# Graph network layers: GIN, APPNP, max convolutions, Chebyshev filters with attention

A Trainium2 kernel in raw Bass, and a series of changes to it. Each change is traced through the code, then its result is given.

The kernel walks edges in 49 groups and nodes in 98 tiles of 512 rows, seven slots per trip, giving 7 edge trips and 14 node trips. Pool gathers and scatters rows by index, the tensor engine transposes and multiplies into PSUM, the scalar and vector engines evacuate and do arithmetic, and SP moves dense tiles and stores tables. Most working buffers are slices carved from one SBUF tensor, `big`, and are reused from phase to phase. Semaphores order the engines: per-slot DMA counts (`ld`, `st`, `wr`, `put`) are compared with running bases from tables such as `WR`, and compute counts such as `done` and `used` are raised by the producing instruction. Barriers, with a drain on each engine, separate the phases.

## The inputs

The reference program's inputs, by name, type and shape:

~~~text
x: float32 [50000, 96]
src: int32 [25000]
dst: int32 [25000]
edge_attr_32: float32 [25000, 32]
L0_gnn_W1: float32 [96, 96]
L0_gnn_b1: float32 [96]
L0_gnn_W2: float32 [96, 96]
L0_gnn_b2: float32 [96]
L2_gnn_W1_msg: float32 [96, 96]
L2_gnn_W1_edge: float32 [32, 96]
L2_gnn_W1_root: float32 [96, 96]
L2_gnn_b1: float32 [96]
L2_gnn_W2_msg: float32 [96, 96]
L2_gnn_W2_edge: float32 [32, 96]
L2_gnn_W2_root: float32 [96, 96]
L2_gnn_b2: float32 [96]
L3_gnn_w2: float32 [2, 96, 96]
L3_gnn_b2: float32 [96]
L3_gnn_w3: float32 [3, 96, 96]
L3_gnn_b3: float32 [96]
L3_gnn_w4: float32 [4, 96, 96]
L3_gnn_b4: float32 [96]
L3_gnn_attn_w: float32 [288, 3]
L3_gnn_attn_b: float32 [3]
L3_gnn_fus_w: float32 [288, 96]
L3_gnn_fus_b: float32 [96]
L3_gnn_bn_gamma: float32 [96]
L3_gnn_bn_beta: float32 [96]
~~~

## The kernel

This version passes the check below. Parts that the changes do not touch are left out, as marked.

~~~python
import concourse.bass as bass
from concourse import mybir
from contextlib import ExitStack
F32 = mybir.dt.float32
F16 = mybir.dt.float16
BF16 = mybir.dt.bfloat16
I32 = mybir.dt.int32
U8 = mybir.dt.uint8
ALU = mybir.AluOpType
ACT = mybir.ActivationFunctionType
AX = mybir.AxisListType
N, E, C, DE = 50000, 25000, 96, 32
P = 128
Q = 4
GRP = P * Q
GROUPS = -(-E // GRP)
TILES = -(-N // GRP)
EP, NP = GROUPS * GRP, TILES * GRP
R = 7
GI, TI = GROUPS // R, TILES // R
assert GI * R == GROUPS and TI * R == TILES
QC = Q * C
TW = 100
HOPS = 16
ALPHA = 0.1
KEEP = 1.0 - ALPHA
EPS = 1e-5
BIG = 3.0e38
FAR = 1 << 17
IDX = GROUPS * Q
def build(nc, t):
    ctx = ExitStack()
    with ctx:
        sb = lambda n, s, d=F32: ctx.enter_context(nc.sbuf_tensor(n, s, d))
        pb = lambda n: ctx.enter_context(nc.psum_tensor(n, [P, 512], F32))
        sem = lambda n: ctx.enter_context(nc.semaphore(n))
        dram = lambda n, s: nc.dram_tensor(n, s, F32, kind="Internal").ap()
# ... lines 38 to 62 left out
        G = sb("G", [P, R, Q * TW])
# ... lines 64 to 69 left out
        state, g0 = big[:, 0, :], big[:, 1, :]
        def carve(at, cols, parts=P):
            flat = big[:, :, :].rearrange("p a n -> p (a n)")
            assert at + cols <= 2 * IDX * C
            return flat[0:parts, at:at + cols]
        ps = ctx.enter_context(nc.psum_tensor("ps", [P, 8, 512], F32))
# ... lines 76 to 96 left out
        def ge(eng, s, v):
            if isinstance(v, int) and v <= 0:
                return
            eng.wait_ge(s, v)
        class Chain:
            def __init__(self, eng, name, at=0):
                self.eng, self.s, self.at, self.n = eng, chain_s[name], at, 0
            def step(self, ins):
                ins.then_inc(self.s, 1)
                self.n += 1
                self.eng.wait_ge(self.s, self.at + self.n)
        chain_at = {"dve": 0, "act": 0, "pool": 0}
        def straight(eng, name):
            return Chain(eng, name, chain_at[name])
        def end_straight(ch, name):
            chain_at[name] += ch.n
        def loop(eng, n, body, name=None, steps=0, first=True):
            at = chain_at[name] if name else 0
            def once(i):
                ch = Chain(eng, name, at + steps * i) if name else None
                body(i, ch)
                assert ch is None or ch.n == steps, (ch.n, steps)
# ... lines 119 to 128 left out
        def barrier(eng, name):
            k = barriers["n"].get(name, 0) + 1
            barriers["n"][name] = k
            eng.drain().then_inc(bar, 1)
            eng.wait_ge(bar, 5 * k)
        S3, GAP3 = [0, 1, 0, 1, 0, 1, 2], [3, 3, 2, 2, 2, 2, 7]
        S2, GAP2 = [0, 1, 0, 1, 0, 1, 0], [1, 3, 2, 2, 2, 2, 2]
        def rows(tab, i, j, base=0, w=None):
            part = tab[bass.ds(i * (R * GRP) + (j * GRP + base), GRP), :]
            if w is not None:
                part = part[:, w[0]:w[1]]
            return part.rearrange("(p q) c -> p q c", p=P)
        def at(i, j, w, n=None, off=0):
            return bass.ds(i * (R * w) + (j * w + off), n or w)
        def v3(ap, w=C):
            return ap.rearrange("p (q c) -> p q c", c=w)
        def spread(ap):
            return ap.unsqueeze(2).to_broadcast([P, Q, C])
        SUM0, DSTS, HOP1, HOP2, HOPL, MAX1, MAX2, CHEB1, CHEB2, CHEB3 = 0, 1, 2, 3, 17, 18, 19, 20, 21, 22
        ROUNDS = (HOPL - HOP2) // 2
        def scans(k):
            return k if isinstance(k, int) and k <= DSTS else k - 1
        SCATTERS = (SUM0, HOPL, MAX1, MAX2, CHEB3)
        TABLES = {k: 0 for k in (SUM0, DSTS, HOPL, MAX1, MAX2, CHEB3)}
        def lagged(i, j, lag):
            if j >= lag:
                return i, j - lag
            return (None, None) if isinstance(i, int) and i == 0 else (i - 1, j - lag + R)
        def pipeline(eng, n, stages, name=None, steps=0, peel=True):
            top = max(lag for lag, _ in stages)
            base = chain_at[name] if name else 0
            per = steps
            def body(i, upto=R, tail=False):
                full = not (isinstance(i, int) and i == 0) and not tail
                ch = None
                if name:
                    start = base if isinstance(i, int) and i == 0 else base + (firstn["n"] + (i - 1) * per if not tail else firstn["n"] + (n - 1) * per)
                    ch = Chain(eng, name, start)
                for j in range(upto):
                    for lag, f in stages:
                        if tail and j >= lag:
                            continue
                        a, b = lagged(i, j, lag)
                        if a is not None:
                            f(a, b, ch)
                return ch
            firstn = {"n": 0}
            ch = body(0)
            if ch:
                firstn["n"] = ch.n
            if n > 1:
                with eng.Fori(1, n) as i:
                    ch = body(i)
                    assert ch is None or ch.n == per, (name, ch.n, per)
            tail = body(n, upto=top, tail=True)
            if name:
                chain_at[name] = base + firstn["n"] + (n - 1) * per + tail.n
        def bases(table):
            out, total = {}, 0
            for phase, per, n in table:
                out[phase] = total
                total += 16 * per * n
            return out, total
        LD, LD_ALL = bases([("keep", 1, GI), ("gin", 2, TI), ("appnp", 2, TI), ("max1", 1, GI), ("conv1", 2, TI),
                            ("max2", 1, GI), ("conv2", 3, TI), ("cheb3", 1, GI), ("attend", 2, TI), ("norm", 2, TI)])
        ST, ST_ALL = bases([("gin", 2, TI), ("appnp", 1, TI), ("conv1", 1, TI), ("conv2", 2, TI), ("attend", 1, TI),
                            ("norm", 1, TI)])
        WR, WR_ALL = bases([("hops", 1, GI * HOPS), ("cheb1", 2, GI), ("cheb2", 2, GI)])
        PUT, PUT_ALL = bases([(k, Q, GI) for k in SCATTERS])
        def ring(start, cols, n=R, parts=P):
            return [carve(start + s * cols, cols, parts) for s in range(n)], start + n * cols
        lay = {}
        edge_f, o = ring(0, 4 * IDX, 1)
        lo_hi = edge_f[0].rearrange("p (k n) -> p k n", k=4)
        onehot, o = ring(o, 2 * (GRP + P) // 2, Q)
        keep_ld, o = ring(o, GRP + 1)
        iota_lo, o = ring(o, GRP // 2, 1)
        iota_hi, o = ring(o, P // 2, 1)
        zeros, o = ring(o, Q * 3 * C, 1)
        node_sc_, o = ring(o, 3 * TILES * Q, 1)
        node_sc = node_sc_[0].rearrange("p (k n) -> p k n", k=3)
        deg, o = ring(o, GRP, 10)
        tri, o = ring(o, P, 1)
        gin0 = o
        w_gin1, o = ring(o, C, 1)
        w_gin2, o = ring(o, C, 1)
# ... lines 215 to 225 left out
        out_sc_, o = ring(o, TILES * Q, 1)
        neg, o = ring(o, EP // 2, 1)
        neg = neg[0].bitcast(BF16)
        w_mix, o = ring(o, C, 2)
# ... lines 230 to 265 left out
        FEATS = [((0, 1), 195), ((0, 1, 2), 99), ((0, 1, 2, 3), 0)]
# ... lines 267 to 278 left out
        KU = {SUM0: 0, HOPL: 1, MAX1: 2, MAX2: 3, CHEB3: 4}
        OUTD = {HOPL: 0, CHEB3: GROUPS}
        nload = {"gin": 2, "conv1": 2, "conv2": 3}
        def cnt(i, j):
            return i * R + j
        block = ctx.enter_context(nc.Block())
        @block.sync
        def _(sp):
            sp.dma_start(src_i[:, :], t["src"].rearrange("(t p q) -> p t q", p=P, q=Q)).then_inc(setup_ld, 16)
            sp.dma_start(dst_i[:, :], t["dst"][1:EP + 1].rearrange("(t p q) -> p t q", p=P, q=Q)).then_inc(setup_ld, 16)
            sp.dma_start(put_i[:, :], t["dst"][2:EP + 2].rearrange("(t p q) -> p t q", p=P, q=Q)).then_inc(setup_ld, 16)
            sp.dma_start(w_gin1[0][0:C, :], t["gin_w1"]).then_inc(setup_ld, 16)
            sp.dma_start(w_gin2[0][0:C, :], t["gin_w2"]).then_inc(setup_ld, 16)
            sp.dma_start(w_gin2[0][C:C + 1, :], t["gin_b2"].rearrange("(o c) -> o c", o=1)).then_inc(setup_ld, 16)
            sp.dma_start(b_gin1[0][0:C, :], t["gin_b1"].rearrange("(c o) -> c o", o=1)).then_inc(setup_ld, 16)
            def load_dst(i, j, ch):
                ge(sp, keeps, cnt(i, j) - R + 1)
                sp.dma_start(keep_ld[j].bitcast(I32)[0:C, :], t["dst"][bass.ds(i * (R * GRP) + j * GRP, GRP + 1)].partition_broadcast(C)).then_inc(ld[j], 16)
# ... lines 297 to 300 left out
            for q in q_tab:
                sp.dma_start(q[EP:EP + GRP, :].rearrange("(p q) c -> p q c", p=P), v3(zeros[0][:, 0:QC])).then_inc(one["zeroed"], 16)
            sp.wait_ge(one["prep_ld"], 16)
            sp.wait_ge(one["zeroed"], 16 * (TILES + 2))
            def dense(ph, loads, stores, per=1):
                def load(i, j, ch):
                    ge(sp, dsem[ph, "used"], per * (cnt(i, j) - R + 1))
                    for dst, src, w in loads:
                        sp.dma_start(v3(dst[j], w), rows(src, i, j)).then_inc(ld[j], 16)
                def store(i, j, ch):
                    ge(sp, dsem[ph, "final"], cnt(i, j) + 1)
                    for src, dst, w in stores:
                        sp.dma_start(rows(dst, i, j), v3(src[j], w)).then_inc(st[j], 16)
                pipeline(sp, TI, [(0, load), (R, store)])
                for j in range(R):
                    sp.wait_ge(st[j], ST[ph] + 16 * len(stores) * TI)
                barrier(sp, "sp")
            dense("gin", [(gin_x, t["x"], C), (gin_z, agg_tab, C)], [(gin_o, hop_tab, C), (gin_a, aug, TW)])
            barrier(sp, "sp")
            def hop_store(k, h, parity):
                def store(i, j):
                    sp.wait_ge(done, h * GROUPS + cnt(i, j) + 1)
                    for n in ((0, 1) if k == HOP1 else (parity,)):
                        sp.dma_start(rows(hop_tab, i, j, NP + n * EP), v3(state[:, at(i, j, QC)])).then_inc(wr[j], 16)
                with sp.Fori(0, GI) as i:
                    for j in range(R):
                        store(i, j)
                for j in range(R):
                    sp.wait_ge(wr[j], h * (16 * GI) + 32 * GI)
                sp.sem_inc(table_written, 1)
            hop_store(HOP1, 0, 0)
            barrier(sp, "sp")
            with sp.Fori(0, ROUNDS) as r:
                hop_store(None, r * 2 + 1, 1)
                hop_store(None, r * 2 + 2, 0)
            barrier(sp, "sp")
            sp.dma_start(out_sc_[0], sc_keep_dram).then_inc(one["prep_ld"], 16)
            for n in range(2):
                sp.dma_start(w_mix[n][0:C, :], t[f"conv{n}_msg"]).then_inc(one["prep_ld"], 16)
                sp.dma_start(w_mix[n][C:P, :], t[f"conv{n}_edge"]).then_inc(one["prep_ld"], 16)
                sp.dma_start(w_root[n][0:C, :], t[f"conv{n}_root"]).then_inc(one["prep_ld"], 16)
                sp.dma_start(w_root[n][C:C + 1, :], t[f"conv{n}_b"].rearrange("(o c) -> o c", o=1)).then_inc(one["prep_ld"], 16)
            dense("appnp", [(d_x, hop_tab, C), (d_z, agg_tab, C)], [(d_o, x2_tab, C)])
            for n, (k, ph) in enumerate(((MAX1, "max1"), (MAX2, "max2"))):
                def load_edges(i, j, ch):
                    ge(sp, mixed, n * GROUPS + cnt(i, j) - GAP3[j] + 1)
                    if n == 0:
                        part = p_tab[bass.ds(i * (2 * R * GRP) + 2 * j * GRP, 2 * GRP), :].rearrange("(p q) c -> p (q c)", p=P)
                        sp.dma_start(part, zeros2[0]).then_inc(one["zeroed"], 16)
                    sp.dma_start(mix_r[S3[j]][C:P, :], t["edge_t"][:, bass.ds(i * (R * GRP) + j * GRP, GRP)]).then_inc(ld[j], 16)
# ... lines 351 to 355 left out
                if n == 0:
                    dense("conv1", [(d_x, x2_tab, C), (d_z, agg_tab, C)], [(d_o, c1_tab, C)])
                else:
                    dense("conv2", [(d_x, c1_tab, C), (d_z, agg_tab, C), (d_w, x2_tab, C)], [(d_o, x3_tab, C), (d_u, u3_tab, C)])
            for n, ph in enumerate(("cheb1", "cheb2")):
                def store_cheb(i, j, ch):
                    sp.wait_ge(done, (HOPS - 1 + n) * GROUPS + cnt(i, j) + 1)
                    sp.dma_start(rows(p_slot, i, j, w=(n * C, n * C + C)), v3(cheb_a[j])).then_inc(wr[j], 16)
                    sp.dma_start(rows(q_tab[n], i, j), v3(cheb_b[j])).then_inc(wr[j], 16)
                with sp.Fori(0, GI) as i:
                    for j in range(R):
                        store_cheb(i, j, None)
                for j in range(R):
                    sp.wait_ge(wr[j], WR[ph] + 32 * GI)
                barrier(sp, "sp")
            def load_p(i, j, ch):
                sp.wait_ge(put[j], PUT[CHEB3] + 64 * i) if not (isinstance(i, int) and i == 0) else None
                sp.dma_start(v3(cheb_p[j], 3 * C)[:, :, 0:2 * C], rows(p_slot, i, j)).then_inc(ld[j], 16)
            pipeline(sp, GI, [(0, load_p)])
            barrier(sp, "sp")
# ... lines 376 to 386 left out
        def _(pl):
# ... lines 388 to 400 left out
                def f(i, j, ch=None):
                    pl.wait_ge(staged, k * GROUPS + cnt(i, j) + 1)
                    pl.sem_inc(pool_turn, 1)
                    for q in range(Q):
                        pl.indirect_dma_start(G[:, j, q * w:q * w + w], None, table,
                                              bass.IndirectOffsetOnAxis(ap=get_st[:, j, q:q + 1], axis=0)).then_inc(got[j], 16)
                return f
            def scatter(k, table, w, src):
                def f(i, j, ch=None):
# ... lines 410 to 418 left out
                    for q in range(Q):
                        pl.indirect_dma_start(table, bass.IndirectOffsetOnAxis(ap=put_st[:, j, q:q + 1], axis=0),
                                              src[j][:, q * w:q * w + w], None, bounds_check=NP - 1, oob_is_err=False).then_inc(put[j], 16)
                return f
            def scatter_pass(k, table, w, to, tw, src):
                pipeline(pl, GI, [(0, gather(k, table, w)), (R, scatter(k, to, tw, src))])
                for j in range(R):
                    pl.wait_ge(put[j], PUT[k] + 64 * GI)
                barrier(pl, "pool")
            def gather_pass(k, table, w):
                f = gather(k, table, w)
                with pl.Fori(0, GI) as i:
                    for j in range(R):
                        f(i, j)
# ... lines 433 to 458 left out
        def _(pe):
# ... lines 460 to 475 left out
                def f(i, j, ch=None):
                    g = scans(k) * GROUPS + cnt(i, j)
                    pe.wait_ge(scanned, g + 1)
                    ge(pe, freed, g - GAP3[j] + 1)
                    for q in range(Q):
                        last = nc.tensor.transpose(pout[S3[j]][:, q * C:q * C + C], sc[0:C, S3[j], q::Q], ident[0:C, 0:C])
                    last.then_inc(tout, 1)
# ... lines 483 to 520 left out
                def f(i, j, ch):
                    pe.wait_ge(dsem[ph, ready], cnt(i, j) + 1)
                    ge(pe, dsem[ph, "used"], cnt(i, j) - GAP2[j] + 1)
                    for q in range(Q):
                        last = nc.tensor.matmul(pmm[S2[j]][:, q * C:q * C + C], lhs[S3[j]][0:C + 1, q * P:(q + 1) * P], weights[0:C + 1, :],
                                                start=True, stop=True)
                    last.then_inc(dsem[ph, "mixed2"], 1)
                return f
            def gin_first(i, j, ch):
                pe.wait_ge(dsem["gin", "copied"], cnt(i, j) + 1)
                ge(pe, dsem["gin", "relued"], cnt(i, j) - GAP3[j] + 1)
                nc.tensor.matmul(pout[S3[j]][0:C, :], w_gin1[0][0:C, :], gin_r[S3[j]][0:C, :],
                                 start=True, stop=True).then_inc(dsem["gin", "mixed1"], 1)
# ... lines 534 to 537 left out
            def scan_pass(k, before=None):
                a, b = turn(k, before=before), turn_back(k)
                with pe.Fori(0, GI) as i:
                    for j in range(R):
                        a(i, j)
                        b(i, j)
# ... lines 544 to 553 left out
                def mix(i, j, ch):
                    g = n * GROUPS + cnt(i, j)
                    pe.wait_ge(moved, GROUPS + g + 1)
                    pe.wait_ge(ld[j], LD[ph] + 16 * (i + 1))
                    ge(pe, scanned, scans(k) * GROUPS + cnt(i, j) - GAP2[j] + 1)
                    nc.tensor.matmul(pmm[S2[j]][0:C, :], w_mix[n], mix_r[S3[j]][:, :], start=True, stop=True).then_inc(mixed, 1)
# ... lines 560 to 568 left out
            for n, (filt, col) in enumerate(FEATS):
                for m, kk in enumerate(filt):
                    rows_out = C + 1 if kk == 0 else C
                    lhs = wh[0][0:C, (filt_at[n] + m) * (C + 1):(filt_at[n] + m) * (C + 1) + rows_out]
                    nc.tensor.matmul(bank[kk][0:rows_out, col:col + C], lhs, fus[0][0:C, n * C:(n + 1) * C],
                                     start=True, stop=True, skip_group_check=True)
            for kk in range(4):
                who = [n for n, (filt, _) in enumerate(FEATS) if kk in filt]
                rows_out = C + 1 if kk == 0 else C
                for x, n in enumerate(who):
                    s0 = (filt_at[n] + kk) * (C + 1)
                    last = nc.tensor.matmul(bank[4 + kk][0:rows_out, 0:3], wh[0][0:C, s0:s0 + rows_out], att[0][0:C, n * 3:n * 3 + 3],
                                            start=(x == 0), stop=(x == len(who) - 1))
            last.then_inc(one["step_pe"], 1)
            barrier(pe, "pe")
            def a_turn(kk):
                def f(i, j, ch):
                    if kk == 0:
                        pe.wait_ge(ld[j], LD["attend"] + 32 * (i + 1))
                    ge(pe, dsem["attend", "copied"], 4 * cnt(i, j) + kk - 1)
                    for q in range(Q):
                        s_ = a_x[j][:, q * C:q * C + C] if kk == 0 else a_p[j][:, q * 3 * C + (kk - 1) * C:q * 3 * C + kk * C]
                        last = nc.tensor.transpose(bank[kk % 2][0:C, q * P:(q + 1) * P], s_, ident[:, :])
                    last.then_inc(dsem["attend", "turned"], 1)
                return f
            def a_mix(i, j, ch):
                pe.wait_ge(one["ones_set"], 3)
                pe.wait_ge(dsem["attend", "copied"], 4 * cnt(i, j) + 4)
                for q in range(Q):
                    ge(pe, dsem["attend", "used"], 4 * cnt(i, j) + q - 3)
                    for kk in range(4):
                        kr = C + 1 if kk == 0 else C
                        last = nc.tensor.matmul(bank[2 + q][:, 0:WIDE[kk]], a_t[S3[j] * 4 + kk][0:kr, q * P:(q + 1) * P], w_feat[kk][0:kr, 0:WIDE[kk]],
                                                start=(kk == 0), stop=(kk == 3), skip_group_check=True)
                    last.then_inc(dsem["attend", "mixed2"], 1)
            def a_back(i, j, ch):
                pe.wait_ge(dsem["attend", "used"], 4 * cnt(i, j) + 4)
                ge(pe, dsem["attend", "final"], cnt(i, j) - GAP2[j] + 1)
                for q in range(Q):
                    last = nc.tensor.transpose(pmm[S2[j]][0:C, q * P:(q + 1) * P], a_h[j][:, q * C:q * C + C], ident[:, :])
                last.then_inc(dsem["attend", "turned2"], 1)
            pipeline(pe, TI, [(0, a_turn(0)), (0, a_turn(1)), (0, a_turn(2)), (0, a_turn(3)), (0, a_mix), (1, a_back)])
            barrier(pe, "pe")
            pe.wait_ge(one["step_dve"], 6)
            for n in range(2):
# ... lines 614 to 618 left out
        def _(act):
            def stage(k, idx):
                def f(i, j, ch=None):
                    ge(act, taken, k * GROUPS + cnt(i, j) - R + 1)
                    nc.scalar.copy(get_st[:, j, :], idx[:, at(i, j, Q)]).then_inc(staged, 1)
                return f
            def finish(k, evacuate=True):
                def f(i, j, ch=None):
                    ge(act, put[j], PUT[k] + 64 * i)
                    nc.scalar.copy(put_st[:, j, :], put_i[:, at(i, j, Q)]).then_inc(put_ready, 1)
                    if evacuate:
                        act.wait_ge(tout, scans(k) * GROUPS + cnt(i, j) + 1)
                        nc.scalar.copy(out_r[:, j, :], pout[S3[j]][:, 0:QC]).then_inc(freed, 1)
                return f
            def stage_pass(k, idx):
                f = stage(k, idx)
                with act.Fori(0, GI) as i:
                    for j in range(R):
                        f(i, j)
            act.wait_ge(one["cleared"], 1)
            with act.Fori(0, TI) as i:
                for j in range(R):
                    act.dma_start(rows(agg_tab, i, j), v3(zeros[0][:, 0:QC])).then_inc(one["zeroed"], 16)
            act.wait_ge(setup_ld, 16 * 7)
            act.wait_ge(one["puts"], 1)
# ... lines 644 to 649 left out
            def copied(ph, dst):
                def f(i, j, ch):
                    act.wait_ge(dsem[ph, "turned"], cnt(i, j) + 1)
                    ge(act, dsem[ph, "mixed1" if ph == "gin" else "mixed2"], cnt(i, j) - GAP3[j] + 1)
                    nc.scalar.copy(dst[S3[j]][0:C, :], pin[S3[j]][0:C, :]).then_inc(dsem[ph, "copied"], 1)
                return f
            def squares(ph, src, sq):
                def f(i, j, ch):
                    act.wait_ge(dsem[ph, "centred"], cnt(i, j) + 1)
                    ge(act, dsem[ph, "reduced"], cnt(i, j) - GAP3[j] + 1)
                    nc.scalar.activation(sq[S3[j]], src[j], ACT.Square).then_inc(dsem[ph, "squared"], 1)
                return f
            def roots(ph, s):
                def f(i, j, ch):
                    act.wait_ge(dsem[ph, "reduced"], cnt(i, j) + 1)
                    nc.scalar.activation(s[j][:, 3 * Q:4 * Q], s[j][:, 2 * Q:3 * Q], ACT.Sqrt, bias=eps_col[:, :], scale=1.0 / C).then_inc(dsem[ph, "rooted"], 1)
                return f
            def gin_relu(i, j, ch):
                act.wait_ge(dsem["gin", "mixed1"], cnt(i, j) + 1)
                ge(act, dsem["gin", "mixed2"], cnt(i, j) - GAP3[j] + 1)
                nc.scalar.activation(gin_h[S3[j]][0:C, :], pout[S3[j]][0:C, :], ACT.Relu, bias=b_gin1[0][0:C, :]).then_inc(dsem["gin", "relued"], 1)
# ... lines 671 to 676 left out
            with act.Fori(0, ROUNDS) as r:
                for h in range(2):
                    act.wait_ge(table_written, r * 2 + (h + 1))
                    stage_pass(r * 2 + (HOP2 + h), hop_i[h])
            act.wait_ge(table_written, HOPS - 1)
            pipeline(act, GI, [(0, stage(HOPL, hop_i[0])), (R, finish(HOPL, evacuate=False))])
            barrier(act, "act")
# ... lines 684 to 699 left out
            def a_copied(kk):
                def f(i, j, ch):
                    act.wait_ge(dsem["attend", "turned"], 4 * cnt(i, j) + kk + 1)
                    ge(act, dsem["attend", "mixed2"], 4 * (cnt(i, j) - GAP3[j] + 1))
                    nc.scalar.copy(a_t[S3[j] * 4 + kk][0:C, :], bank[kk % 2][0:C, :]).then_inc(dsem["attend", "copied"], 1)
                return f
            def a_exp(i, j, ch):
                act.wait_ge(dsem["attend", "topped"], cnt(i, j) + 1)
                nc.scalar.activation(a_s[j][:, Q:4 * Q], a_s[j][:, Q:4 * Q], ACT.Exp).then_inc(dsem["attend", "raised"], 1)
# ... lines 709 to 716 left out
        def _(dve):
            V = nc.vector
# ... lines 719 to 741 left out
            def keep_flags(i, j, ch):
                dve.wait_ge(ld[j], LD["keep"] + 16 * (i + 1))
                row = keep_ld[j].bitcast(I32)
                V.tensor_tensor(keep[0:C, at(i, j, GRP)], row[0:C, 1:GRP + 1], row[0:C, 0:GRP], ALU.is_equal).then_inc(keeps, 1)
            def onehots(i, j, ch):
                ge(dve, one["histed"], cnt(i, j))
# ... lines 748 to 773 left out
            D = [d[0:TILES, :] for d in deg]
# ... lines 775 to 803 left out
            def centre(ph, y, s, ch, j, sem_):
                ch.step(V.tensor_reduce(s[j][:, 0:Q], v3(y[j]), AX.X, ALU.add))
                ch.step(V.tensor_scalar(s[j][:, Q:2 * Q], s[j][:, 0:Q], -1.0 / C, None, ALU.mult))
                V.tensor_tensor(v3(y[j]), v3(y[j]), spread(s[j][:, Q:2 * Q]), ALU.add).then_inc(dsem[ph, "centred"], 1)
            def reduce(ph, sq, s):
                def f(i, j, ch):
                    dve.wait_ge(dsem[ph, "squared"], cnt(i, j) + 1)
                    V.tensor_reduce(s[j][:, 2 * Q:3 * Q], v3(sq[S3[j]]), AX.X, ALU.add).then_inc(dsem[ph, "reduced"], 1)
                return f
            def scaled(ph, y, s, ch, i, j, out, nst):
                dve.wait_ge(dsem[ph, "rooted"], cnt(i, j) + 1)
                ch.step(V.reciprocal(s[j][:, 0:Q], s[j][:, 3 * Q:4 * Q]))
                ge(dve, st[j], ST[ph] + 16 * nst * i)
                return V.tensor_tensor(v3(out[j]), v3(y[j]), spread(s[j][:, 0:Q]), ALU.mult)
            def gin_sum(i, j, ch):
                dve.wait_ge(ld[j], LD["gin"] + 32 * (i + 1))
                V.tensor_tensor(gin_z[j], gin_z[j], gin_x[j], ALU.add).then_inc(dsem["gin", "summed"], 1)
            def gin_res(i, j, ch):
                dve.wait_ge(dsem["gin", "mixed2"], cnt(i, j) + 1)
                V.tensor_tensor(gin_y[j], pmm[S2[j]][:, 0:QC], gin_x[j], ALU.add).then_inc(dsem["gin", "used"], 1)
                dve.wait_ge(dsem["gin", "used"], cnt(i, j) + 1)
                centre("gin", gin_y, gin_s, ch, j, None)
            def gin_out(i, j, ch):
                ch.step(scaled("gin", gin_y, gin_s, ch, i, j, gin_o, 2))
                row = v3(gin_a[j], TW)
                sc_ = node_sc[:, :, at(i, j, Q)]
                V.tensor_copy(row[:, :, C:C + 3], sc_.rearrange("p k q -> p q k"))
                V.tensor_tensor(row[:, :, 0:C], v3(gin_o[j]), spread(sc_[:, 1, :]), ALU.mult).then_inc(dsem["gin", "final"], 1)
            pipeline(dve, TI, [(0, gin_sum), (3, gin_res), (4, reduce("gin", gin_sq, gin_s)), (5, gin_out)], "dve", steps=R * 4)
            barrier(dve, "dve")
            def dst_rows(i, j):
                dve.wait_ge(got[j], 64 * (DSTS * GI + i + 1))
                row = v3(G[:, j, :], TW)
                V.tensor_copy(sd_in[:, at(i, j, Q)], row[:, :, C + 1])
                V.tensor_copy(w_out[:, at(i, j, Q)], row[:, :, C + 2])
                V.tensor_copy(v3(g0[:, at(i, j, QC)]), row[:, :, 0:C]).then_inc(taken, 1)
            with dve.Fori(0, GI) as i:
                for j in range(R):
# ... lines 842 to 849 left out
            def hop(k, h, old, last=False):
                sc_f = scan(k)
                def f(i, j, ch):
                    g = scans(k) * GROUPS + cnt(i, j)
                    if old is g0:
                        ge(dve, got[j], 64 * (HOP1 * GI + i + 1))
                        V.tensor_copy(hop_i[0][:, at(i, j, Q)], v3(G[:, j, :], TW)[:, :, C]).then_inc(moved, 1)
                    sc_f(i, j)
                    dve.wait_ge(tout, g + 1)
                    a, b = tmp[:, j % 2, :], at(i, j, QC)
                    V.tensor_tensor(a, pout[S3[j]][:, 0:QC], old[:, b], ALU.add).then_inc(freed, 1)
                    dve.wait_ge(freed, g + 1)
                    ch.step(V.tensor_tensor(v3(a), v3(a), spread(w_hop[:, at(i, j, Q)]), ALU.mult))
                    if not last:
                        V.scalar_tensor_tensor(state[:, b], g0[:, b], ALPHA, a, ALU.mult, ALU.add).then_inc(done, 1)
                    else:
                        ch.step(V.scalar_tensor_tensor(a, g0[:, b], ALPHA - 1.0, a, ALU.mult, ALU.add))
                        dve.wait_ge(put_ready, KU[HOPL] * GROUPS + cnt(i, j) + 1)
                        V.tensor_tensor(v3(out_r[:, j, :]), v3(a), spread(sd_in[:, at(i, j, Q)]), ALU.mult).then_inc(outdone, 1)
                return f
            def hop_pass(k, old, start, steps=R, last=False):
                f = hop(k, None, old, last)
                with dve.Fori(0, GI) as i:
                    ch = Chain(dve, "dve", start + i * steps)
                    for j in range(R):
                        f(i, j, ch)
                    assert ch.n == steps
            hop_pass(HOP1, g0, chain_at["dve"])
            chain_at["dve"] += R * GI
            ch = straight(dve, "dve")
            dve.wait_ge(moved, GROUPS)
            dve.wait_ge(done, GROUPS)
            ch.step(V.tensor_scalar(flag, hop_i[0][:, :], float(NP), None, ALU.is_ge))
            ch.step(V.scalar_tensor_tensor(hop_i[1][:, :], flag, float(EP), hop_i[0][:, :], ALU.mult, ALU.add))
            ch.step(V.tensor_scalar(digit, hop_i[0][:, :], float(NP + EP), None, ALU.subtract))
            ch.step(V.tensor_tensor(digit, digit, flag, ALU.mult))
            ch.step(V.tensor_scalar(q_i[:, :], digit, float(EP), None, ALU.add))
            end_straight(ch, "dve")
            barrier(dve, "dve")
            with dve.Fori(0, ROUNDS) as r:
                for h in range(2):
                    hop_pass(r * 2 + (HOP2 + h), state, r * (2 * R * GI) + (chain_at["dve"] + h * R * GI))
            chain_at["dve"] += ROUNDS * 2 * R * GI
            hop_pass(HOPL, state, chain_at["dve"], steps=2 * R, last=True)
            chain_at["dve"] += 2 * R * GI
            barrier(dve, "dve")
            def appnp_res(i, j, ch):
                dve.wait_ge(ld[j], LD["appnp"] + 32 * (i + 1))
                V.scalar_tensor_tensor(d_y[j], d_x[j], 2.0, d_z[j], ALU.mult, ALU.add).then_inc(dsem["appnp", "used"], 1)
                dve.wait_ge(dsem["appnp", "used"], cnt(i, j) + 1)
                centre("appnp", d_y, d_s, ch, j, None)
            def ln_out(ph, nst):
                def f(i, j, ch):
                    scaled(ph, d_y, d_s, ch, i, j, d_o, nst).then_inc(dsem[ph, "final"], 1)
                return f
# ... lines 905 to 916 left out
            for n, k in enumerate((MAX1, MAX2)):
                def move(i, j, ch):
                    g = n * GROUPS + cnt(i, j)
                    dve.wait_ge(taken, k * GROUPS + cnt(i, j) + 1)
                    ge(dve, mixed, g - GAP3[j] + 1)
                    V.tensor_copy(mix_r[S3[j]][0:C, :], pin[S3[j]][0:C, :]).then_inc(moved, 1)
# ... lines 923 to 925 left out
                def conv_res(i, j, ch):
# ... lines 927 to 935 left out
                    else:
                        V.tensor_tensor(d_y[j], pmm[S2[j]][:, 0:QC], d_z[j], ALU.add).then_inc(dsem[ph, "used"], 1)
                        dve.wait_ge(dsem[ph, "used"], cnt(i, j) + 1)
                        ge(dve, st[j], ST[ph] + 16 * i)
                        V.scalar_tensor_tensor(d_o[j], d_y[j], 0.01, d_y[j], ALU.mult, ALU.max).then_inc(dsem[ph, "final"], 1)
                def conv_out(i, j, ch):
                    ch.step(scaled(ph, d_y, d_s, ch, i, j, d_o, 2))
                    V.tensor_tensor(v3(d_u[j]), v3(d_o[j]), spread(out_sc_[0][:, at(i, j, Q)]), ALU.mult).then_inc(dsem[ph, "final"], 1)
                if n:
                    pipeline(dve, TI, [(1, conv_res), (2, reduce(ph, d_sq, d_s)), (3, conv_out)], "dve", steps=R * 6)
# ... lines 946 to 948 left out
            for n, k in enumerate((CHEB1, CHEB2)):
                sc_f = scan(k)
                def cheb(i, j, ch):
# ... lines 952 to 955 left out
                    w = spread(w_out[:, at(i, j, Q)])
                    V.tensor_tensor(v3(cheb_a[j]), v3(pout[S3[j]][:, 0:QC]), w, ALU.mult).then_inc(freed, 1)
                    dve.wait_ge(freed, g + 1)
                    V.tensor_tensor(v3(cheb_b[j]), v3(cheb_a[j]), w, ALU.mult).then_inc(done, 1)
                with dve.Fori(0, GI) as i:
                    for j in range(R):
# ... lines 962 to 964 left out
            def cheb_last(i, j, ch):
# ... lines 966 to 968 left out
                a, b = tmp[:, j % 2, :], v3(cheb_p[j], 3 * C)
                V.tensor_tensor(v3(a), v3(pout[S3[j]][:, 0:QC]), spread(w_out[:, at(i, j, Q)]), ALU.mult).then_inc(freed, 1)
                dve.wait_ge(freed, g + 1)
                dve.wait_ge(ld[j], LD["cheb3"] + 16 * (i + 1))
                V.scalar_tensor_tensor(b[:, :, 2 * C:3 * C], v3(a), -2.0, b[:, :, 0:C], ALU.mult, ALU.add).then_inc(outdone, 1)
            with dve.Fori(0, GI) as i:
                for j in range(R):
# ... lines 976 to 979 left out
            W = lambda n, m: wt[0][0:C, (filt_at[n] + m) * C:(filt_at[n] + m + 1) * C]
            H = lambda n, m: wh[0][0:C, (filt_at[n] + m) * (C + 1):(filt_at[n] + m) * (C + 1) + C]
# ... lines 982 to 988 left out
            V.tensor_scalar(H(2, 2), W(2, 2), 2.0, None, ALU.mult)
            V.tensor_scalar(H(2, 3), W(2, 3), 2.0, None, ALU.mult)
            for n in range(3):
                c = filt_at[n] * (C + 1) + C
                last = V.tensor_copy(wh[0][0:C, c:c + 1], wb[0][0:C, n:n + 1])
            ch.step(last)
            dve.sem_inc(one["step_dve"], 1)
            dve.wait_ge(one["step_pe"], 3)
            for kk in range(4):
                kr = C + 1 if kk == 0 else C
                V.tensor_copy(w_feat[kk][0:kr, LOGIT:LOGIT + 3], bank[4 + kk][0:kr, 0:3])
                V.tensor_copy(w_feat[kk][0:kr, 0:C], bank[kk][0:kr, 0:C])
                if WIDE[kk] > C + 3:
                    ch.step(V.tensor_copy(w_feat[kk][0:kr, C + 3:WIDE[kk]], bank[kk][0:kr, C + 3:WIDE[kk]]))
            ch.step(V.tensor_tensor(w_feat[0][C:C + 1, LOGIT:LOGIT + 3], w_feat[0][C:C + 1, LOGIT:LOGIT + 3], att_b[0][C:C + 1, :], ALU.add))
            end_straight(ch, "dve")
            barrier(dve, "dve")
            for s_ in range(3):
                V.memset(a_t[s_ * 4][C:C + 1, :], 1.0).then_inc(one["ones_set"], 1)
            wide = ps[:, 2:2 + Q, :]
            def a_soft(i, j, ch):
                dve.wait_ge(dsem["attend", "mixed2"], 4 * cnt(i, j) + 4)
                s_ = a_s[j]
                logit = wide[:, :, LOGIT:LOGIT + 3]
                e3 = s_[:, Q:4 * Q].rearrange("p (q k) -> p q k", k=3)
                ch.step(V.tensor_reduce(s_[:, 0:Q], logit, AX.X, ALU.max))
                V.tensor_tensor(e3, logit, s_[:, 0:Q].unsqueeze(2).to_broadcast([P, Q, 3]), ALU.subtract).then_inc(dsem["attend", "topped"], 1)
                dve.wait_ge(dsem["attend", "raised"], cnt(i, j) + 1)
                ch.step(V.tensor_reduce(s_[:, 4 * Q:5 * Q], e3, AX.X, ALU.add))
                ch.step(V.reciprocal(s_[:, 4 * Q:5 * Q], s_[:, 4 * Q:5 * Q]))
                ch.step(V.tensor_tensor(e3, e3, s_[:, 4 * Q:5 * Q].unsqueeze(2).to_broadcast([P, Q, 3]), ALU.mult))
                ge(dve, st[j], ST["attend"] + 16 * i)
                for n in (2, 1, 0):
                    col = FEATS[n][1]
                    for q in range(Q):
                        h = a_h[j][:, q * C:q * C + C]
                        ins = V.scalar_tensor_tensor(h, wide[:, q, col:col + C], e3[:, q, n:n + 1], fus_b[0][:, :] if n == 2 else h, ALU.mult, ALU.add)
                        if n == 0:
                            ins.then_inc(dsem["attend", "used"], 1)
                        elif q == Q - 1:
                            ch.step(ins)
            def a_stats(i, j, ch):
                dve.wait_ge(dsem["attend", "turned2"], cnt(i, j) + 1)
                V.bn_stats(stats[0][0:C, at(i, j, 6)], pmm[S2[j]][0:C, :]).then_inc(dsem["attend", "final"], 1)
            pipeline(dve, TI, [(0, a_soft), (1, a_stats)], "dve", steps=R * 6)
            ch = straight(dve, "dve")
# ... lines 1035 to 1041 left out
            ch.step(V.bn_aggr(b_[:, 0:2], stats[0][0:C, :]))
            dve.sem_inc(one["step_dve"], 1)
            dve.wait_ge(one["step_act"], 3)
            ch.step(V.reciprocal(b_[:, 3:4], b_[:, 2:3]))
# ... lines 1046 to 1048 left out
            V.tensor_copy(bn_wide[0][0:C, :], b_[:, 6:7].to_broadcast([C, P]))
            ch.step(V.tensor_copy(bn_wide[1][0:C, :], b_[:, 7:8].to_broadcast([C, P])))
            dve.sem_inc(one["step_dve"], 1)
            dve.wait_ge(one["step_pe"], 4)
            ch.step(V.tensor_copy(bn_row[0], bank[0][:, 0:2 * C]))
            end_straight(ch, "dve")
            barrier(dve, "dve")
            def norm_res(i, j, ch):
                dve.wait_ge(ld[j], LD["norm"] + 32 * (i + 1))
                y = v3(d_y[j])
                row = lambda a: bn_row[0][:, a:a + C].unsqueeze(1).to_broadcast([P, Q, C])
                ch.step(V.tensor_tensor(y, v3(d_z[j]), row(0), ALU.mult))
                ch.step(V.tensor_tensor(y, y, row(C), ALU.add))
                V.scalar_tensor_tensor(y, y, 0.0, v3(d_x[j]), ALU.max, ALU.add).then_inc(dsem["norm", "used"], 1)
                dve.wait_ge(dsem["norm", "used"], cnt(i, j) + 1)
                centre("norm", d_y, d_s, ch, j, None)
            pipeline(dve, TI, [(0, norm_res), (1, reduce("norm", d_sq, d_s)), (2, ln_out("norm", 1))], "dve", steps=R * 5)
            barrier(dve, "dve")
def kernel(**inp):
    import numpy as np
    import concourse.bacc as bacc
    from concourse.bass_utils import run_bass_kernel_spmd as run
    nc = bacc.Bacc("TRN2", target_bir_lowering=False, num_devices=1, dynamic_dma_scratch_size=8192)
    a = {k: np.asarray(v) for k, v in inp.items()}
    f = np.float32
    def padded(v, n, fill, front=()):
        out = np.full((len(front) + n,) + v.shape[1:], fill, v.dtype)
        if front:
            out[:len(front)] = front
        out[len(front):len(front) + len(v)] = v
        return out
    arrays = {
        "x": padded(a["x"], NP, 0),
        "src": padded(a["src"], EP, N),
        "dst": padded(a["dst"], EP + 1, N, front=(-1,)),
        "edge_t": np.ascontiguousarray(padded(a["edge_attr_32"], EP, 0).T),
        "gin_w1": a["L0_gnn_W1"], "gin_b1": a["L0_gnn_b1"], "gin_w2": a["L0_gnn_W2"], "gin_b2": a["L0_gnn_b2"],
        "cheb_w": np.concatenate([w.T for n in (2, 3, 4) for w in a[f"L3_gnn_w{n}"]], axis=1),
        "cheb_b": np.stack([a[f"L3_gnn_b{n}"] for n in (2, 3, 4)], axis=1),
        "att_w": a["L3_gnn_attn_w"].reshape(3, C, 3).transpose(1, 0, 2).reshape(C, 9),
        "att_b": a["L3_gnn_attn_b"],
        "fus_w": a["L3_gnn_fus_w"].reshape(3, C, C).transpose(1, 0, 2).reshape(C, 3 * C),
        "fus_b": a["L3_gnn_fus_b"], "bn_g": a["L3_gnn_bn_gamma"], "bn_b": a["L3_gnn_bn_beta"],
    }
    arrays["dst"][-1] = N + 1
    for n in range(2):
        for part, name in (("msg", "_msg"), ("edge", "_edge"), ("root", "_root")):
            arrays[f"conv{n}_{part}"] = a[f"L2_gnn_W{n + 1}{name}"]
        arrays[f"conv{n}_b"] = a[f"L2_gnn_b{n + 1}"]
    arrays = {k: np.ascontiguousarray(v) for k, v in arrays.items()}
    t = {k: nc.dram_tensor("in_" + k, v.shape, mybir.dt.from_np(v.dtype), kind="ExternalInput").ap() for k, v in arrays.items()}
    t["out"] = nc.dram_tensor("out", (NP, C), F32, kind="ExternalOutput").ap()
    build(nc, t)
    r = run(nc, [{"in_" + k: v for k, v in arrays.items()}], core_ids=[0])
    return r.results[0]["out"][:N]
~~~

## The check

Each version is built for the chip and then run in the instruction-level simulator with its race detector on. The run must end, and the outputs must be finite and agree with the reference within bounds. A version can fail by a data race (a PSUM bank conflict among them), a semaphore race, a deadlock, NaN or inf, wrong values, a read of memory that it has not written, or a refusal by the build. The simulator fills memory that was never written with NaN and refuses most reads of bytes that still belong to an earlier tile.

## Change 1, to the kernel above

~~~diff
--- before.py
+++ after.py
@@ -193,7 +193,7 @@
                             ("max2", 1, GI), ("conv2", 3, TI), ("cheb3", 1, GI), ("attend", 2, TI), ("norm", 2, TI)])
         ST, ST_ALL = bases([("gin", 2, TI), ("appnp", 1, TI), ("conv1", 1, TI), ("conv2", 2, TI), ("attend", 1, TI),
                             ("norm", 1, TI)])
-        WR, WR_ALL = bases([("hops", 1, GI * HOPS), ("cheb1", 2, GI), ("cheb2", 2, GI)])
+        WR, WR_ALL = bases([("hops", 1, GI * (HOPS - 1)), ("cheb1", 2, GI), ("cheb2", 2, GI)])
         PUT, PUT_ALL = bases([(k, Q, GI) for k in SCATTERS])
         def ring(start, cols, n=R, parts=P):
             return [carve(start + s * cols, cols, parts) for s in range(n)], start + n * cols
@@ -320,13 +320,12 @@
             def hop_store(k, h, parity):
                 def store(i, j):
                     sp.wait_ge(done, h * GROUPS + cnt(i, j) + 1)
-                    for n in ((0, 1) if k == HOP1 else (parity,)):
-                        sp.dma_start(rows(hop_tab, i, j, NP + n * EP), v3(state[:, at(i, j, QC)])).then_inc(wr[j], 16)
+                    sp.dma_start(rows(hop_tab, i, j, NP + parity * EP), v3(state[:, at(i, j, QC)])).then_inc(wr[j], 16)
                 with sp.Fori(0, GI) as i:
                     for j in range(R):
                         store(i, j)
                 for j in range(R):
-                    sp.wait_ge(wr[j], h * (16 * GI) + 32 * GI)
+                    sp.wait_ge(wr[j], h * (16 * GI) + 16 * GI)
                 sp.sem_inc(table_written, 1)
             hop_store(HOP1, 0, 0)
             barrier(sp, "sp")
@@ -592,7 +591,7 @@
                     last.then_inc(dsem["attend", "turned"], 1)
                 return f
             def a_mix(i, j, ch):
-                pe.wait_ge(one["ones_set"], 3)
+                pe.wait_ge(one["ones_set"], 1)
                 pe.wait_ge(dsem["attend", "copied"], 4 * cnt(i, j) + 4)
                 for q in range(Q):
                     ge(pe, dsem["attend", "used"], 4 * cnt(i, j) + q - 3)
@@ -1064,6 +1063,7 @@
                 centre("norm", d_y, d_s, ch, j, None)
             pipeline(dve, TI, [(0, norm_res), (1, reduce("norm", d_sq, d_s)), (2, ln_out("norm", 1))], "dve", steps=R * 5)
             barrier(dve, "dve")
+OUTS = ["out"]
 def kernel(**inp):
     import numpy as np
     import concourse.bacc as bacc
~~~

The change makes `hop_store` write one copy of `state` in `HOP1`, adjusts its `wr` wait and the `WR` table, lowers `a_mix`'s `ones_set` wait to 1, and adds `OUTS`. Two things are to be checked: whether every `hop_tab` row gathered through `hop_i[1]` is written beforehand and counted in `wr`, and whether all three `a_t` memsets precede the matmuls reading them.

`HOP1` now stores `state` at `NP + parity * EP` with parity 0, the copy that `hop_i[0]` addresses. `hop_i[1]` adds `EP` where `hop_i[0]` is at least `NP`, so it addresses the second copy. Its first use waits at `act.wait_ge(table_written, r * 2 + (h + 1))` for 2, and that increment follows `hop_store(None, r * 2 + 1, 1)`, which writes all 49 groups of the second copy. Each of the 15 calls adds 112 to `wr[j]`; the wait `h * (16 * GI) + 16 * GI` is the running total, 1680 at `h` = 14, and `WR["cheb1"]` is 16 × 7 × 15 = 1680.

The first `ones_set` increment is attached to the memset of `a_t[0]`, which `a_mix` reads at `j` = 0. `a_t[4]` is read from tile 1, after `used` reaches 4 + 0 − 3 = 1, and `a_t[8]` from tile 6, after 21. Those increments sit on `a_soft` instructions issued behind all three memsets on the vector engine's strict FIFO, with waited-on operations between. Every read is covered.

Verdict: it passes the check.

Result: the version passed the check.

## Change 2, to the kernel above

~~~diff
--- before.py
+++ after.py
@@ -592,7 +592,7 @@
                     last.then_inc(dsem["attend", "turned"], 1)
                 return f
             def a_mix(i, j, ch):
-                pe.wait_ge(one["ones_set"], 3)
+                pe.wait_ge(one["ones_set"], 1)
                 pe.wait_ge(dsem["attend", "copied"], 4 * cnt(i, j) + 4)
                 for q in range(Q):
                     ge(pe, dsem["attend", "used"], 4 * cnt(i, j) + q - 3)
~~~

The change lowers the value of `one["ones_set"]` that `a_mix` waits for on the tensor engine from 3 to 1. Two things are to be checked: whether the first increment covers the row of `a_t[0]` that the first `a_mix` reads, and whether `dsem["attend", "used"]` orders the memsets of `a_t[4]` and `a_t[8]` before the matmuls that read them.

Each memset in `V.memset(a_t[s_ * 4][C:C + 1, :], 1.0).then_inc(one["ones_set"], 1)` carries its own increment, and the first is that of `a_t[0]`. The Trainium skill's PSUM page says that an update attached to an engine instruction fires on its completion. `S3[0]` is 0, so `a_mix` for tile 0 takes row `C` from `a_t[0]`. A count of 1 means that this row is written.

Tile 1 has `S3[1]` = 1 and reads `a_t[4]`. Before its first matmul it executes `ge(pe, dsem["attend", "used"], 4 * cnt(i, j) + q - 3)` with 4 + 0 − 3 = 1. `a_t[8]` is first read at `j` = 6, where `S3[6]` is 2 and the value is 24 + 0 − 3 = 21.

`used` first rises on the `n == 0` operation of `a_soft` for tile 0. That stands behind all three memsets in the vector engine's strict FIFO, and six `ch.step` waits on vector operations issued after the memsets come first. Both rows are written before any matmul takes them.

Verdict: it passes the check.

Result: the version passed the check.

## Change 3, on top of change 2

~~~diff
--- before.py
+++ after.py
@@ -1004,7 +1004,8 @@
             end_straight(ch, "dve")
             barrier(dve, "dve")
             for s_ in range(3):
-                V.memset(a_t[s_ * 4][C:C + 1, :], 1.0).then_inc(one["ones_set"], 1)
+                V.memset(a_t[s_ * 4][C:C + 1, :], 1.0)
+            dve.sem_inc(one["ones_set"], 1)
             wide = ps[:, 2:2 + Q, :]
             def a_soft(i, j, ch):
                 dve.wait_ge(dsem["attend", "mixed2"], 4 * cnt(i, j) + 4)
@@ -1064,6 +1065,7 @@
                 centre("norm", d_y, d_s, ch, j, None)
             pipeline(dve, TI, [(0, norm_res), (1, reduce("norm", d_sq, d_s)), (2, ln_out("norm", 1))], "dve", steps=R * 5)
             barrier(dve, "dve")
+OUTS = ["out"]
 def kernel(**inp):
     import numpy as np
     import concourse.bacc as bacc
~~~

The change takes the `ones_set` increment off the three `a_t` memsets, issues one `dve.sem_inc` after the loop instead, and adds `OUTS`. Two things are to be checked: whether `a_mix`'s wait for `ones_set` at 1 implies that the memset of `a_t[0]` has written its row, and whether the memsets of `a_t[4]` and `a_t[8]` are ordered before the matmuls reading them.

`a_mix` for tile 0 runs behind two waits: `pe.wait_ge(one["ones_set"], 1)` and `copied` at 4. `S3[0]` is 0 and `WIDE[0]` belongs to `kk` = 0, so its first matmul reads `a_t[0][0:97, 0:128]`, row 96 being the ones row. The four `copied` increments come from scalar copies into rows `0:C`, which say nothing of row 96. `ones_set` now rises through `dve.sem_inc`, issued by the sequencer; by the Trainium skill's PSUM page such an operation follows the dispatch of earlier instructions and is no completion signal. The memsets themselves report nothing.

The rows of `a_t[4]` and `a_t[8]` are reached only after `used` is 1 (tile 1) and 21 (tile 6). These counts are raised by vector operations of `a_soft` that run behind the memsets, so both rows are ordered.

For tile 0 the `used` values run from −3 to 0 and `ge` returns at once. The order of events dispatch of the memsets, `sem_inc`, matmul read, completion of the `a_t[0]` memset is allowed, so the matmul races with that write to `big`.

Verdict: it fails with a data race.

Result: the version failed with a data race.

~~~text
RaceCondition: Single-core race (core 0)
READ(big) without proper synchronization with prior op WRITE(big) which is DVE instruction #7822, but this READ is only synchronized with DVE instructions through #7821.
Prior Instruction I-16609 : DVE Memset wait:S[bar]>=75 out=[dt.float32@big_set+3639444:[[37632, 1], [1, 512]]] mode=Const constant=1065353216 
Current Instruction I-8349 :  PE Matmult wait:S[attend_copied]>=4 out=[dt.float32@ps_set+1024:[[4096, 128], [1, 291]]] in=[dt.float32@big_set+14856:[[37632, 97], [1, 291]], dt.float32@big_set+26772:[[37632, 97], [1, 128]]] start_tensor_calc=True stop_tensor_calc=False tile_size=(128, 128) tile_position=(0, 0) 
~~~
